# A change to a kernel

A Trainium2 kernel in raw Bass. Each change is traced through the code before it is run; then its result is given, and at the end why.

## The inputs

From the reference program:

~~~python
kernel_name = 'mk_seq_preln_d1_jaxref_r8_38cda3'
_drawn_inputs = setup_inputs
def setup_inputs(seed: int=0):
    np.random.seed(seed)
    _w = jnp.asarray
    def _L0_attn_setup():
        import jax, jax.numpy as jnp
        import numpy as np
        HEADS, D_MODEL, D_V = (16, 128, 64)
        D_K = D_MODEL // HEADS
        key = jax.random.key(seed)
        k1, k2, k3, k4, k5 = jax.random.split(key, 5)
        B, T = (2, 256)
        s = 1.0 / np.sqrt(D_MODEL)
        return {'x': jax.random.normal(k1, (B, T, D_MODEL), dtype=jnp.float32), 'Wq': jax.random.normal(k2, (D_MODEL, HEADS * D_K), dtype=jnp.float32) * s, 'Wk': jax.random.normal(k3, (D_MODEL, HEADS * D_K), dtype=jnp.float32) * s, 'Wv': jax.random.normal(k4, (D_MODEL, HEADS * D_V), dtype=jnp.float32) * s, 'Wo': jax.random.normal(k5, (HEADS * D_V, D_MODEL), dtype=jnp.float32) * (1.0 / np.sqrt(HEADS * D_V))}
    _L0_attn_in = _L0_attn_setup()
    def _L0_ffn_setup():
        import jax, jax.numpy as jnp
        import numpy as np
        NUM_EXPERTS = 8
        EXPERT_CAPACITY = 2.0
        key = jax.random.key(seed)
        k1, k2, k3, k4 = jax.random.split(key, 4)
        B, T, C, H, E = (4, 512, 128, 512, NUM_EXPERTS)
        x = jax.random.normal(k1, (B, T, C), jnp.float32)
        gate_w = jax.random.normal(k2, (C, E), jnp.float32) * 0.02
        w1 = jax.random.normal(k3, (E, C, H), jnp.float32) * 0.02
        w2 = jax.random.normal(k4, (E, H, C), jnp.float32) * 0.02
        return {'x': x, 'gate_w': gate_w, 'w1': w1, 'w2': w2}
    _L0_ffn_in = _L0_ffn_setup()
    _d = {'L0_attn_x': _L0_attn_in['x'], 'L0_attn_Wq': _L0_attn_in['Wq'], 'L0_attn_Wk': _L0_attn_in['Wk'], 'L0_attn_Wv': _L0_attn_in['Wv'], 'L0_attn_Wo': _L0_attn_in['Wo'], 'L0_ffn_gate_w': _L0_ffn_in['gate_w'], 'L0_ffn_w1': _L0_ffn_in['w1'], 'L0_ffn_w2': _L0_ffn_in['w2']}
    _x0 = _d['L0_attn_x']
    _d['L0_attn_x'] = jax.random.normal(jax.random.fold_in(jax.random.key(seed), 1), (16, 256, 128), dtype=_x0.dtype)
    del _x0
    return _d
def setup_inputs(seed=0):
    import zlib
    import numpy as np
    out = dict(_drawn_inputs(seed))
    spreads = {}
    factors = {'L0_ffn_gate_w': 5.358, 'L0_ffn_w1': 4.79, 'L0_ffn_w2': 4.711}
    for name, (base, spread) in spreads.items():
        noise = np.random.default_rng([zlib.crc32(name.encode()), seed]).standard_normal(out[name].shape)
        drawn = base * np.exp(spread * noise) if base else spread * noise
        out[name] = jnp.asarray(drawn.astype(out[name].dtype))
    for name, factor in factors.items():
        out[name] = (out[name] * factor).astype(out[name].dtype)
    return out
~~~

## The kernel

This version passes the check below. Parts that the changes do not touch are left out, as marked.

~~~python
import numpy as np
import concourse.bass as bass
from concourse import mybir
from contextlib import ExitStack
F32 = mybir.dt.float32
F32R = mybir.dt.float32r
BF16 = mybir.dt.bfloat16
U32 = mybir.dt.uint32
ALU = mybir.AluOpType
ACT = mybir.ActivationFunctionType
AX = mybir.AxisListType
P = 128
B, T, D = 16, 256, 128
TB = T // P
H, DK, DV = 16, 8, 64
HG = 4
G = H // HG
ROWS = P // HG
HALF = P // 2
UNITS = B * G
E, FF = 8, 512
CAP = 2 * T // E
HC = FF // P
EPS = 1e-5
MASKED = -1e30
RING = 2
def has(index, n):
    return not isinstance(index, int) or 0 <= index < n
def await_count(engine, sem, count):
    if not isinstance(count, int) or count > 0:
        engine.wait_ge(sem, count)
def bcast(ap, axis, n):
    ap = ap.unsqueeze(axis)
    shape = list(ap.shape)
    shape[axis] = n
    return ap.broadcast_to(shape)
def f32(ap):
    return ap.bitcast(F32)
def block_kernel(nc, x, w_q, w_k, w_v, w_o, gate_w, w1, w2, out):
    x_tiles = x.rearrange("b (t p) d -> p (b t) d", p=P)
    out_tiles = out.rearrange("b (t p) d -> p (b t) d", p=P)
    with ExitStack() as ctx:
        def sb(name, shape, dt=F32, scope=ctx):
            return scope.enter_context(nc.sbuf_tensor(name, shape, dt))
        def sem(name, scope=ctx):
            return scope.enter_context(nc.semaphore(name))
        x_all = sb("x_all", [P, B * TB, D])
        xg_hi = sb("xg_hi", [P, B * TB, D], F32R)
        xg_lo = sb("xg_lo", [P, B * TB, D], F32R)
        gate_logit = sb("gate_logit", [P, B * TB, E])
        ident = sb("ident", [P, P])
        w1_raw = sb("w1_raw", [P, E, FF])
        with nc.sbuf_tensor("k_diag_even", [P, G, HG, T], F32R) as k_diag_even:
            pass
        w2_sb = sb("w2_sb", [P, E, HC, D])
        experts_loaded = sem("experts_loaded")
        attention(nc, x_tiles, w_q, w_k, w_v, w_o, gate_w, w1, w2,
                  x_all, xg_hi, xg_lo, gate_logit, ident, w1_raw, w2_sb, k_diag_even, experts_loaded)
        experts(nc, out_tiles, x_all, xg_hi, xg_lo, gate_logit, ident, w1_raw, w2_sb,
                experts_loaded)
def attention(nc, x_tiles, w_q, w_k, w_v, w_o, gate_w, w1, w2,
              x_all, xg_hi, xg_lo, gate_logit, ident, w1_raw, w2_sb, k_diag_even, experts_loaded):
    with ExitStack() as ctx:
        def sb(name, shape, dt=F32):
            return ctx.enter_context(nc.sbuf_tensor(name, shape, dt))
        def ps(name, shape):
            return ctx.enter_context(nc.psum_tensor(name, shape, F32))
        def sem(name):
            return ctx.enter_context(nc.semaphore(name))
# ... lines 70 to 95 left out
        xn2 = sb("xn2", [P, TB, D])
# ... lines 97 to 105 left out
        q_rows = nc.dram_tensor("q_rows", [H, 4, DK, T], F32).ap()
        k_rows = nc.dram_tensor("k_rows", [H, 4, DK, T], F32).ap()
# ... lines 108 to 118 left out
        XPARTS = (0, 1, 4, 8, 12, 16)
# ... lines 120 to 165 left out
        xn2_ready = sem("xn2_ready")
        x2T_done = sem("x2T_done")
        x2T_ready = sem("x2T_ready")
        xg_hi_done = sem("xg_hi_done")
        xg_lo_done = sem("xg_lo_done")
        gate_done = sem("gate_done")
        gate_ready = sem("gate_ready")
        QK_STORES = 16 * 8
        QK_LOADS = 16 * (1 + HG)
        Q_HI, Q_LO = (0, q_rows, (0, 1)), (0, q_rows, (2, 3))
        K_HI, K_LO = (1, k_rows, (0, 2)), (1, k_rows, (1, 3))
        def store_rows(engine, source, rows):
            w, to, copies = rows
            for copy in copies:
                engine.dma_start(to[:, copy, :, :], f32(source[:, w, :])).then_inc(qk_stored, 16)
        def batches(engine, batch):
            for b in range(-2, 4):
                batch(b, b % 2)
            with engine.Fori(2, (B - 2) // 2) as pair:
                for k in range(2):
                    batch(pair * 2 + k, k)
            for b in range(B - 2, B + 3):
                batch(b, b % 2)
        block = ctx.enter_context(nc.Block())
        @block.sync
        def _(sp):
            def load_x(i):
                part = slice(XPARTS[i] * TB, XPARTS[i + 1] * TB)
                sp.dma_start(x_all[:, part, :], x_tiles[:, part, :]).then_inc(x_loaded[i], 16)
            load_x(0)
            sp.dma_start(wqk_raw[:, 0, :], w_q).then_inc(wqk_loaded, 16)
            sp.dma_start(wqk_raw[:, 1, :], w_k).then_inc(wqk_loaded, 16)
            sp.dma_start(wv_raw[:, :], w_v).then_inc(wv_loaded, 16)
            load_x(1)
            sp.dma_start(wo_sb[:, :, :], w_o.rearrange("(c p) n -> p c n", p=P)).then_inc(wo_loaded, 16)
            sp.dma_start(gate_sb[:, :], gate_w).then_inc(wo_loaded, 16)
            for b in range(B):
                sp.wait_ge(qk_hi_done, b + 1)
                await_count(sp, qk_loaded, QK_LOADS * b)
                store_rows(sp, qk_hi, Q_HI)
                if b > 0:
                    store_rows(sp, qk_hi, K_HI)
                sp.wait_ge(qk_lo_done, b + 1)
                store_rows(sp, qk_lo, Q_LO)
                if b > 0:
                    store_rows(sp, qk_lo, K_LO)
                sp.wait_ge(qk_stored, QK_STORES * (b + 1))
                if b < RING:
                    sp.wait_ge(zeroed, b + 1)
                await_count(sp, s1_done, G * (b - 1))
                sp.dma_start(f32(qT[b % RING][:, :, :]),
                             q_rows.rearrange("(j i) r d t -> (i r d) j t", j=G)).then_inc(qk_loaded, 16)
                for i in range(HG):
                    sp.dma_start(f32(k_diag[b % RING][i * ROWS:(i + 1) * ROWS, :, i, :]),
                                 k_rows.rearrange("(j i) r d t -> i (r d) j t", j=G)[i]).then_inc(qk_loaded, 16)
                if b == 0:
                    for i in range(2, len(XPARTS) - 1):
                        load_x(i)
                if b == 1:
                    sp.dma_start(w1_raw[:, :, :], w1.rearrange("e c h -> c e h")).then_inc(experts_loaded, 16)
            sp.wait_ge(s1_done, G * (B - 1))
            sp.dma_start(w2_sb[:, :, :, :], w2.rearrange("e (k p) c -> p e k c", p=P)).then_inc(experts_loaded, 16)
        @block.gpsimd
        def _(pool):
            nc.gpsimd.memset(ident[:, :], 0.0).then_inc(consts, 1)
            nc.gpsimd.memset(ident_bf[:, :], 0.0).then_inc(consts, 1)
            nc.gpsimd.memset(causal[:, :], 0.0).then_inc(consts, 1)
            nc.gpsimd.memset(neg_half[:, :], -0.5)
            nc.gpsimd.memset(eps_sb[:, :], EPS).then_inc(consts, 1)
            pool.wait_ge(consts, 4)
            for m in (ident, ident_bf):
                nc.gpsimd.affine_select(out=m[:, :], in_=m[:, :], compare_op=ALU.not_equal, fill=1.0, base=0,
                                        pattern=[[-1, P]], channel_multiplier=1).then_inc(consts2, 1)
            nc.gpsimd.affine_select(out=causal[:, :], in_=causal[:, :], compare_op=ALU.is_ge, fill=MASKED,
                                    base=0, pattern=[[-1, P]], channel_multiplier=1).then_inc(consts2, 1)
            def zeros_and_masks():
                nc.gpsimd.memset(f32(k_diag[0][:, :, :, :]), 0.0).then_inc(zeroed, 1)
# ... lines 243 to 301 left out
        def _(act):
            act.wait_ge(wqk_loaded, 32)
            for w in range(2):
                nc.scalar.activation(wqk_hi[:, w, :], wqk_raw[:, w, :], ACT.Copy,
                                     scale=(DK ** -0.5 if w == 0 else 1.0)).then_inc(w_hi, 1)
            def exps(r, block_, scores, keys, first, done):
                for i in range(HG):
                    last = nc.scalar.activation(
                        prob[r][:, first + i * keys:first + (i + 1) * keys], scores[:, i, :], ACT.Exp,
                        bias=neg_max[:, r, block_, i:i + 1], accum_out=sums[:, r, block_, i:i + 1])
                last.then_inc(done, 1)
            def batch(b, par):
                for j in range(G):
                    u = b * G + j
                    r1, r2, rm = (j + 1) % RING, j % RING, (j + 1) % RING
                    if has(u + 1, UNITS):
                        act.wait_ge(max0, u + 2)
                        await_count(act, normed, u * 2)
                        exps(r1, 0, s0_ps, P, 0, exp0)
                    if j == 2 and has(b + 2, B):
                        act.wait_ge(xT_done, b + 3)
                        nc.scalar.activation(xT_hi[par][:, :], misc_ps[0][:, 0:T], ACT.Copy).then_inc(xT_hi_done, 1)
                    if j == 3 and has(b + 2, B):
                        act.wait_ge(qk_done, b + 3)
                        await_count(act, qk_stored, QK_STORES * (b + 2))
                        nc.scalar.activation(qk_hi[:, :, :], misc_ps[0][:, :].rearrange("p (a t) -> p a t", a=2),
                                             ACT.Copy).then_inc(qk_hi_done, 1)
                        if isinstance(b, int) and b == -2:
                            act.wait_ge(qk_hi_done, 1)
                            store_rows(act, qk_hi, K_HI)
                            act.wait_ge(wv_loaded, 16)
                            nc.scalar.activation(wv_hi[:, :], wv_raw[:, :], ACT.Copy).then_inc(w_hi, 1)
                            act.wait_ge(qk_lo_done, 1)
                            store_rows(act, qk_lo, K_LO)
                    if has(u - 1, UNITS):
                        act.wait_ge(t_done, (u - 1) * 3 + 1)
                        await_count(act, ctx_done, u - 2)
                        nc.scalar.activation(probT[rm][:, 0:512], t_ps[rm][:, :], ACT.Copy).then_inc(t_act, 1)
                    if has(u + 1, UNITS):
                        act.wait_ge(max1, u + 2)
                        exps(r1, 1, s1_ps, T, HG * P, exp1)
                    if has(u - 1, UNITS):
                        act.wait_ge(t_done, (u - 1) * 3 + 2)
                        nc.scalar.activation(probT[rm][:, 512:1024], t_ps[1 - rm][:, :], ACT.Copy).then_inc(t_act, 1)
                    if has(u + 2, UNITS):
                        w, q = u + 2, (j + 2) % G
                        vb = par if j < 2 else 1 - par
                        act.wait_ge(v_done, w + 1)
                        await_count(act, ctx_done, w - q - G)
                        nc.scalar.activation(v_sb[vb][:, q % 2, (q // 2) * 512:(q // 2 + 1) * 512],
                                             misc_ps[0][:, :], ACT.Copy).then_inc(v_ready, 1)
                    if j == 1 and has(b - 2, B):
                        act.wait_ge(xn2_ready, b - 1)
                        nc.scalar.activation(xg_hi[:, bass.ds((b - 2) * TB, TB), :], xn2[:, :, :],
                                             ACT.Copy).then_inc(xg_hi_done, 1)
            batches(act, batch)
        @block.vector
        def _(dve):
            def norm_stats(src, bn, mv, bn_done, bn_count, stats_done):
                nc.vector.memset(holds_wait[:, :], 0.0)
                for tb in range(TB):
                    last = nc.vector.bn_stats(bn[:, tb, :], src(tb))
                last.then_inc(bn_done, 1)
                dve.wait_ge(bn_done, bn_count)
                nc.vector.memset(holds_wait[:, :], 0.0)
                for tb in range(TB):
                    last = nc.vector.bn_aggr(mv[:, tb, :], bn[:, tb, :])
                last.then_inc(stats_done, 1)
            def norm(dst, src, mv, rstd, done):
                for tb in range(TB):
                    last = nc.vector.tensor_scalar(dst[:, tb, :], src(tb), mv[:, tb, 0:1], rstd[:, tb:tb + 1],
                                                   ALU.subtract, ALU.mult)
                last.then_inc(done, 1)
            def split_qk_weights():
                dve.wait_ge(w_hi, 2)
                nc.vector.scalar_tensor_tensor(out=wqk_lo[:, 0, :], in0=wqk_raw[:, 0, :], scalar=DK ** -0.5,
                                               in1=f32(wqk_hi[:, 0, :]), op0=ALU.mult, op1=ALU.subtract).then_inc(w_lo, 1)
                nc.vector.tensor_tensor(wqk_lo[:, 1, :], wqk_raw[:, 1, :], f32(wqk_hi[:, 1, :]),
                                        ALU.subtract).then_inc(w_lo, 1)
            def batch(b, par):
                for j in range(G):
# ... lines 383 to 415 left out
                    if j == 0 and has(b - 2, B):
                        dve.wait_ge(rstd2_done, b - 1)
                        await_count(dve, x2T_done, b - 2)
                        await_count(dve, xg_lo_done, b - 2)
                        norm(xn2, lambda tb: x_all[:, (b - 2) * TB + tb, :], mv2, rstd2, xn2_ready)
                    if j == 0 and has(b - 3, B):
                        dve.wait_ge(gate_done, b - 2)
# ... lines 423 to 428 left out
                    if j == 2 and has(b + 2, B):
                        dve.wait_ge(xT_hi_done, b + 3)
                        nc.vector.tensor_tensor(xT_lo[par][:, :], misc_ps[0][:, 0:T], f32(xT_hi[par][:, :]),
                                                ALU.subtract).then_inc(xT_ready, 1)
                    if j == 3 and has(b + 2, B):
                        dve.wait_ge(qk_hi_done, b + 3)
                        nc.vector.tensor_tensor(qk_lo[:, :, :], misc_ps[0][:, :].rearrange("p (a t) -> p a t", a=2),
                                                f32(qk_hi[:, :, :]), ALU.subtract).then_inc(qk_lo_done, 1)
                        if isinstance(b, int) and b == -2:
                            dve.wait_ge(w_hi, 3)
                            nc.vector.tensor_tensor(wv_lo[:, :], wv_raw[:, :], f32(wv_hi[:, :]), ALU.subtract).then_inc(w_lo, 1)
                    if j == 2 and has(b - 2, B):
                        dve.wait_ge(xg_hi_done, b - 1)
                        tiles = bass.ds((b - 2) * TB, TB)
                        nc.vector.tensor_tensor(xg_lo[:, tiles, :], xn2[:, :, :], f32(xg_hi[:, tiles, :]),
                                                ALU.subtract).then_inc(xg_lo_done, 1)
                    if has(u - 2, UNITS):
                        dve.wait_ge(ctx_done, u - 1)
                        await_count(dve, wo_done, u - 3)
# ... lines 448 to 463 left out
            def split_product(out_, w_h, w_l, x_h, x_l):
                nc.tensor.matmul(out_, w_h, x_h, start=True, stop=False)
                nc.tensor.matmul(out_, w_h, x_l, start=False, stop=False)
                return nc.tensor.matmul(out_, w_l, x_h, start=False, stop=True)
# ... lines 468 to 594 left out
                        nc.tensor.matmul(s0_ps[:, :, :], qT[kb][:, q, 0:P], k_diag[kb][:, q, :, 0:P], start=False, stop=True,
                                         skip_group_check=True).then_inc(s0_done, 1)
            batches(pe, batch)
def experts(nc, out_tiles, x_all, xg_hi, xg_lo, gate_logit, ident, w1_raw, w2_sb, experts_loaded):
    with ExitStack() as ctx:
        def sb(name, shape, dt=F32):
            return ctx.enter_context(nc.sbuf_tensor(name, shape, dt))
        def ps(name, shape):
            return ctx.enter_context(nc.psum_tensor(name, shape, F32))
        def sem(name):
            return ctx.enter_context(nc.semaphore(name))
        TILES = B * TB
        EP = E // 2
        QB = 4
        LB = 2
        LOADS = B // LB
        STEPS = range(-4, B + 2)
        LAST = B - QB
        w1_hi = sb("w1_hi", [P, E, FF], F32R)
        w1_lo = sb("w1_lo", [P, E, FF], F32R)
# ... lines 615 to 619 left out
        left = sb("left", [P, T])
        top8 = sb("top8", [P, CAP // 8, 8])
        top_at = sb("top_at", [P, CAP // 8, 8], U32)
        tok_row = sb("tok_row", [P, CAP], BF16)
        tok_twice = sb("tok_twice", [P, 2, CAP])
        prob_twice = sb("prob_twice", [P, 2, CAP])
        slot_tok = sb("slot_tok", [P, EP, B])
        slot_prob = sb("slot_prob", [P, EP, B])
        tok_no = sb("tok_no", [P, TB])
        col_no = sb("col_no", [P, T], BF16)
        toks = [sb(f"toks{r}", [P, LB, E * CAP], BF16) for r in range(RING)]
        pick = [sb(f"pick{r}", [P, TB, E * CAP], F32R) for r in range(RING)]
        xin_hi = [sb(f"xin_hi{r}", [P, E, QB, CAP], F32R) for r in range(RING)]
        xin_lo = [sb(f"xin_lo{r}", [P, E, QB, CAP], F32R) for r in range(RING)]
        hT = [w1_raw[:, r * EP:(r + 1) * EP, :].rearrange("p (h a) (k n) -> p h (a k) n", h=2, n=QB * CAP)
              for r in range(RING)]
        y_sb = [sb(f"y_sb{r}", [P, QB, D]) for r in range(RING)]
        y_parts = [sb(f"y_parts{r}", [P, QB, EP, 2, D], F32R) for r in range(RING)]
        place = [sb(f"place{r}", [P, EP, T], F32R) for r in range(RING)]
        tok_rows = nc.dram_tensor("tok_rows", [P, CAP], BF16).ap()
        pick_hi_ps = [ps(f"pick_hi_ps{r}", [P, E, CAP]) for r in range(RING)]
        pick_lo_ps = [ps(f"pick_lo_ps{r}", [P, E, CAP]) for r in range(RING)]
        h_ps = [ps(f"h_ps{r}", [P, 2, QB * CAP]) for r in range(RING)]
        y_ps = ps("y_ps", [P, QB, D])
        out_ps = ps("out_ps", [P, TB, 2, D])
        last_place = [part[:, :, :].rearrange("p t (a n) -> p (t a) n", a=2) for part in pick]
        last_out_ps = [to[:, :, :].rearrange("p (t a e) s -> p t a (e s)", t=TB, a=2)
                       for to in (*pick_hi_ps, *pick_lo_ps)]
        def out_ps_of(b):
            return out_ps[:, :, :, :] if b < LAST else last_out_ps[b - LAST]
        def place_of(b):
            return place[b % RING][:, :, :] if b < B - RING else last_place[b % RING]
        numbered = sem("numbered")
        route = sem("route")
        weight_done = sem("weight_done")
        probsT_done = sem("probsT_done")
        rounds = sem("rounds")
        found = sem("found")
        row_ready = sem("row_ready")
        row_stored = sem("row_stored")
        toks_loaded = [sem(f"toks_loaded{i}") for i in range(LOADS)]
        twice_ready = sem("twice_ready")
        twiceT_done = sem("twiceT_done")
        slots_ready = sem("slots_ready")
        w1_hi_done = sem("w1_hi_done")
        w1_ready = sem("w1_ready")
        pick_ready = sem("pick_ready")
        pick_done = sem("pick_done")
        xin_hi_ready = sem("xin_hi_ready")
        xin_lo_ready = sem("xin_lo_ready")
        h_done = sem("h_done")
# ... lines 671 to 680 left out
        block = ctx.enter_context(nc.Block())
        @block.sync
        def _(sp):
            sp.wait_ge(row_ready, 1)
            sp.dma_start(tok_rows, tok_row[:, :]).then_inc(row_stored, 16)
            sp.wait_ge(row_stored, 16)
            rows = tok_rows.rearrange("(b e) s -> b (e s)", e=E)
            for i in range(LOADS):
                await_count(sp, pick_ready, (i - 1) * LB)
                sp.dma_start(toks[i % RING][:, :, :],
                             bcast(rows[i * LB:(i + 1) * LB, :], 0, P)).then_inc(toks_loaded[i], 16)
            with sp.Fori(0, B) as b:
                sp.wait_ge(out_ready, b + 1)
                sp.dma_start(out_tiles[:, bass.ds(b * TB, TB), :], x_all[:, bass.ds(b * TB, TB), :]).then_inc(stored, 16)
            sp.wait_ge(stored, 16 * B)
        @block.gpsimd
        def _(pool):
            nc.gpsimd.iota(tok_no[:, :], pattern=[[P, TB]], base=0, channel_multiplier=1,
                           allow_small_or_imprecise_dtypes=True).then_inc(numbered, 1)
            nc.gpsimd.iota(col_no[:, :], pattern=[[1, T]], base=0, channel_multiplier=0,
                           allow_small_or_imprecise_dtypes=True).then_inc(numbered, 1)
            pool.wait_ge(experts_loaded, 32)
            for ep in range(EP):
                pair = slice(2 * ep, 2 * ep + 2)
                pool.wait_ge(w1_hi_done, ep + 1)
                nc.gpsimd.tensor_tensor(w1_lo[:, pair, :], w1_raw[:, pair, :], f32(w1_hi[:, pair, :]),
                                        ALU.subtract).then_inc(w1_ready, 1)
            for m in range(B):
                parts = y_parts[m // QB % RING]
                pool.wait_ge(y_hi_ready, m + 1)
                nc.gpsimd.tensor_tensor(parts[:, :, m % EP, 1, :], y_sb[m % RING][:, :, :],
                                        f32(parts[:, :, m % EP, 0, :]), ALU.subtract).then_inc(y_lo_ready, 1)
        @block.scalar
        def _(act):
            act.wait_ge(route, 2)
            nc.scalar.activation(shifted[:, :, :], shifted[:, :, :], ACT.Exp).then_inc(weight_done, 1)
            act.wait_ge(experts_loaded, 32)
            for ep in range(EP):
                pair = slice(2 * ep, 2 * ep + 2)
                nc.scalar.activation(w1_hi[:, pair, :], w1_raw[:, pair, :], ACT.Copy).then_inc(w1_hi_done, 1)
            def split_y(m):
                act.wait_ge(y_ready, m + 1)
                await_count(act, out_done, (m // QB - 1) * QB)
                nc.scalar.activation(y_parts[m // QB % RING][:, :, m % EP, 0, :], y_sb[m % RING][:, :, :],
                                     ACT.Copy).then_inc(y_hi_ready, 1)
            for n in STEPS:
                b = n + 4
                if has(b, B):
                    act.wait_ge(pick_done, b + 1)
                    await_count(act, h_done, (b // QB - 1) * 16)
                    nc.scalar.activation(xin_hi[b // QB % RING][:, :, b % QB, :], pick_hi_ps[b % RING][:, :, :],
                                         ACT.Copy).then_inc(xin_hi_ready, 1)
                m = n - 2
                if has(n, B):
                    if n < RING:
                        act.wait_ge(w1_ready, EP // RING * (n + 1))
                    await_count(act, y_done, n - 1)
                    for k in range(4):
                        if k == 2 and has(m, B):
                            split_y(m)
                        act.wait_ge(h_done, 4 * n + k + 1)
                        nc.scalar.activation(hT[n % RING][:, k // 2, 2 * (k % 2):2 * (k % 2) + 2, :],
                                             h_ps[k % 2][:, :, :], ACT.Gelu).then_inc(h_ready, 1)
                elif has(m, B):
                    split_y(m)
        @block.vector
        def _(dve):
# ... lines 748 to 764 left out
            for k in range(CAP // 8):
# ... lines 766 to 769 left out
                if k < CAP // 8 - 1:
                    dve.wait_ge(found, k + 1)
                    nc.vector.match_replace(out=left[:, :], in_to_replace=top8[:, k, :], in_values=left[:, :],
                                            imm_value=-1.0).then_inc(rounds, 1)
            dve.wait_ge(found, CAP // 8)
            at = top_at[:, :, :].rearrange("p k s -> p (k s)")
            nc.vector.tensor_copy(tok_row[:, :], at).then_inc(row_ready, 1)
            nc.vector.tensor_copy(tok_twice[:, :, :], bcast(at, 1, 2)).then_inc(twice_ready, 1)
            nc.vector.tensor_copy(prob_twice[:, :, :],
                                  bcast(top8[:, :, :].rearrange("p k s -> p (k s)"), 1, 2)).then_inc(twice_ready, 1)
            dve.wait_ge(twiceT_done, 1)
            for to, source in ((slot_tok, h_ps[1][:, 0, 0:P]), (slot_prob, h_ps[1][:, 0, P:2 * P])):
                by_pair = source.rearrange("p (b ep h) -> p h ep b", b=B, h=2)
                for half in range(2):
                    rows = slice(half * CAP, (half + 1) * CAP)
                    nc.vector.tensor_copy(to[rows, :, :], by_pair[rows, half, :, :]).then_inc(slots_ready, 1)
            dve.wait_ge(numbered, 2)
            def picks(b):
                if has(b, B):
                    if b % LB == 0:
                        dve.wait_ge(toks_loaded[b // LB], 16)
                    await_count(dve, pick_done, b - 1)
                    for tb in range(TB):
                        last = nc.vector.tensor_scalar(pick[b % RING][:, tb, :], toks[b // LB % RING][:, b % LB, :],
                                                       tok_no[:, tb:tb + 1], None, ALU.is_equal)
                    last.then_inc(pick_ready, 1)
            def placing(b):
                for ep in range(EP):
                    last = nc.vector.tensor_scalar(place_of(b)[:, ep, :], col_no[:, :],
                                                   slot_tok[:, ep, b:b + 1], None, ALU.is_equal)
                last.then_inc(place_ready, 1)
            def add_out(b):
                tiles = slice(b * TB, (b + 1) * TB)
                dve.wait_ge(out_done, b + 1)
                nc.vector.tensor_tensor(x_all[:, tiles, :], out_ps_of(b)[:, :, 0, :], x_all[:, tiles, :],
                                        ALU.add).then_inc(out_hi_added, 1)
                dve.wait_ge(out_hi_added, b + 1)
                nc.vector.tensor_tensor(x_all[:, tiles, :], out_ps_of(b)[:, :, 1, :], x_all[:, tiles, :],
                                        ALU.add).then_inc(out_ready, 1)
            picks(0)
            for n in STEPS:
                picks(n + 5)
                b = n + 4
                if has(b, B):
                    dve.wait_ge(pick_done, b + 1)
                    await_count(dve, h_done, (b // QB - 1) * 16)
                    nc.vector.tensor_copy(xin_lo[b // QB % RING][:, :, b % QB, :], pick_lo_ps[b % RING][:, :, :]).then_inc(xin_lo_ready, 1)
                b = n - 5
                if has(b, LAST):
                    add_out(b)
# ... lines 820 to 822 left out
                    placing(b)
                b = n
                if B - RING <= b < B:
                    dve.wait_ge(pick_done, B)
                    placing(b)
                m = n - 1
                if has(m, B):
                    if m == 0:
                        dve.wait_ge(slots_ready, 4)
                    dve.wait_ge(y_done, m + 1)
                    await_count(dve, y_lo_ready, m - 1)
# ... lines 834 to 839 left out
        def _(pe):
            def out_product(b, pairs):
                for tb in range(TB):
                    for ep in pairs:
                        last = nc.tensor.matmul(out_ps_of(b)[:, tb, :, :], place_of(b)[:, ep, tb * P:(tb + 1) * P],
                                                y_parts[b // QB % RING][:, b % QB, ep, :, :],
                                                start=(ep == 0 and (b < LAST or tb == 0)), stop=(ep == EP - 1),
                                                skip_group_check=b >= LAST)
                return last
# ... lines 849 to 854 left out
            nc.tensor.transpose(h_ps[1][:, 0, P:2 * P], prob_twice[:, :, :].rearrange("p h s -> p (h s)"),
                                ident[:, :]).then_inc(twiceT_done, 1)
            for n in STEPS:
                b = n + 4
                if has(b, B):
                    pe.wait_ge(pick_ready, b + 1)
                    await_count(pe, xin_hi_ready, b - 1)
                    await_count(pe, xin_lo_ready, b - 1)
                    for part, to in ((xg_hi, pick_hi_ps[b % RING]), (xg_lo, pick_lo_ps[b % RING])):
                        for tb in range(TB):
                            last = nc.tensor.matmul(to[:, :, :], part[:, b * TB + tb, :], pick[b % RING][:, tb, :],
                                                    start=(tb == 0), stop=(tb == TB - 1))
                    last.then_inc(pick_done, 1)
                if has(n, B):
                    if n == 0:
                        pe.wait_ge(slots_ready, 4)
                    if n < EP:
                        pe.wait_ge(w1_ready, n + 1)
                    quarter = n // QB
                    pe.wait_ge(xin_hi_ready, (quarter + 1) * QB)
                    pe.wait_ge(xin_lo_ready, (quarter + 1) * QB)
                    for k in range(4):
                        e = 2 * (n % EP) + k // 2
                        await_count(pe, h_ready, 4 * n + k - 1)
                        for c in range(2):
                            hidden = slice((2 * (k % 2) + c) * P, (2 * (k % 2) + c + 1) * P)
                            xh = xin_hi[quarter % RING][:, e, :, :].rearrange("p b s -> p (b s)")
                            xl = xin_lo[quarter % RING][:, e, :, :].rearrange("p b s -> p (b s)")
                            to = h_ps[k % 2][:, c, :]
                            nc.tensor.matmul(to, w1_hi[:, e, hidden], xh, start=True, stop=False)
                            nc.tensor.matmul(to, w1_hi[:, e, hidden], xl, start=False, stop=False)
                            last = nc.tensor.matmul(to, w1_lo[:, e, hidden], xh, start=False, stop=True)
                        last.then_inc(h_done, 1)
                b = n - 5
                if has(b, LAST):
                    pe.wait_ge(place_ready, b + 1)
                    pe.wait_ge(y_lo_ready, (b // QB + 1) * EP)
                    await_count(pe, out_ready, b)
                    out_product(b, range(EP)).then_inc(out_done, 1)
                m = n - 1
                if has(m, B):
# ... lines 896 to 914 left out
INPUTS = ["L0_attn_x", "L0_attn_Wq", "L0_attn_Wk", "L0_attn_Wv", "L0_attn_Wo",
          "L0_ffn_gate_w", "L0_ffn_w1", "L0_ffn_w2"]
def kernel(**inputs):
# ... lines 918 to 921 left out
    for name in INPUTS:
        a = np.ascontiguousarray(inputs[name])
        arrays[f"in_{name}"] = a
        aps.append(nc.dram_tensor(f"in_{name}", a.shape, mybir.dt.from_np(a.dtype), kind="ExternalInput").ap())
    result = nc.dram_tensor("out_0", [B, T, D], F32, kind="ExternalOutput").ap()
# ... lines 927 to 930 left out
~~~

## The check

Each version is built for the chip and then run in the instruction-level simulator with its race detector on. The run must end, and the outputs must be finite and agree with the reference within bounds. A version can fail by a data race, a semaphore race, a deadlock, NaN or inf, wrong values, a read of memory that it has not written, or a refusal by the build. The simulator fills memory that was never written with NaN and refuses most reads of bytes that still belong to an earlier tile. The race detector takes semaphore waits and drains, with what follows from them, as order. Queue order serves between TensorE's matmuls and transposes, except in the row-tile case below; on another engine it does not order a compute instruction's write after an earlier compute instruction's read, whatever the distance. It also counts as data races, when nothing orders them, two engines on one PSUM bank and 32-partition quadrant, reads included; two matmuls from different row tiles of one tiling mode into one bank and quadrant; and two Pool instructions in which different Q7 cores both read or both write the same 16 partitions, the cores being counted from each operand's start partition. A wait on an engine's compute instruction covers its earlier compute instructions. Most reads of SBUF or PSUM bytes last written under another tensor's name are refused, padding included.

## Change 1, to the kernel above

~~~diff
--- before.py
+++ after.py
@@ -45,8 +45,6 @@
         def sem(name, scope=ctx):
             return scope.enter_context(nc.semaphore(name))
         x_all = sb("x_all", [P, B * TB, D])
-        xg_hi = sb("xg_hi", [P, B * TB, D], F32R)
-        xg_lo = sb("xg_lo", [P, B * TB, D], F32R)
         gate_logit = sb("gate_logit", [P, B * TB, E])
         ident = sb("ident", [P, P])
         w1_raw = sb("w1_raw", [P, E, FF])
@@ -54,12 +52,14 @@
             pass
         w2_sb = sb("w2_sb", [P, E, HC, D])
         experts_loaded = sem("experts_loaded")
+        xn2_stored = sem("xn2_stored")
+        xn2_rows = nc.dram_tensor("xn2_rows", [B * T, D], F32).ap()
         attention(nc, x_tiles, w_q, w_k, w_v, w_o, gate_w, w1, w2,
-                  x_all, xg_hi, xg_lo, gate_logit, ident, w1_raw, w2_sb, k_diag_even, experts_loaded)
-        experts(nc, out_tiles, x_all, xg_hi, xg_lo, gate_logit, ident, w1_raw, w2_sb,
-                experts_loaded)
+                  x_all, xn2_rows, gate_logit, ident, w1_raw, w2_sb, k_diag_even, experts_loaded, xn2_stored)
+        experts(nc, out_tiles, x_all, xn2_rows, gate_logit, ident, w1_raw, w2_sb,
+                experts_loaded, xn2_stored)
 def attention(nc, x_tiles, w_q, w_k, w_v, w_o, gate_w, w1, w2,
-              x_all, xg_hi, xg_lo, gate_logit, ident, w1_raw, w2_sb, k_diag_even, experts_loaded):
+              x_all, xn2_rows, gate_logit, ident, w1_raw, w2_sb, k_diag_even, experts_loaded, xn2_stored):
     with ExitStack() as ctx:
         def sb(name, shape, dt=F32):
             return ctx.enter_context(nc.sbuf_tensor(name, shape, dt))
@@ -166,8 +166,6 @@
         xn2_ready = sem("xn2_ready")
         x2T_done = sem("x2T_done")
         x2T_ready = sem("x2T_ready")
-        xg_hi_done = sem("xg_hi_done")
-        xg_lo_done = sem("xg_lo_done")
         gate_done = sem("gate_done")
         gate_ready = sem("gate_ready")
         QK_STORES = 16 * 8
@@ -199,7 +197,13 @@
             load_x(1)
             sp.dma_start(wo_sb[:, :, :], w_o.rearrange("(c p) n -> p c n", p=P)).then_inc(wo_loaded, 16)
             sp.dma_start(gate_sb[:, :], gate_w).then_inc(wo_loaded, 16)
+            def store_tokens(b):
+                sp.wait_ge(xn2_ready, b + 1)
+                sp.dma_start(xn2_rows[b * T:(b + 1) * T, :].rearrange("(t p) d -> p t d", p=P),
+                             xn2[:, :, :]).then_inc(xn2_stored, 16)
             for b in range(B):
+                if b >= 4:
+                    store_tokens(b - 4)
                 sp.wait_ge(qk_hi_done, b + 1)
                 await_count(sp, qk_loaded, QK_LOADS * b)
                 store_rows(sp, qk_hi, Q_HI)
@@ -223,8 +227,12 @@
                         load_x(i)
                 if b == 1:
                     sp.dma_start(w1_raw[:, :, :], w1.rearrange("e c h -> c e h")).then_inc(experts_loaded, 16)
+            store_tokens(B - 4)
             sp.wait_ge(s1_done, G * (B - 1))
             sp.dma_start(w2_sb[:, :, :, :], w2.rearrange("e (k p) c -> p e k c", p=P)).then_inc(experts_loaded, 16)
+            for b in range(B - 3, B):
+                store_tokens(b)
+            sp.wait_ge(xn2_stored, 16 * B)
         @block.gpsimd
         def _(pool):
             nc.gpsimd.memset(ident[:, :], 0.0).then_inc(consts, 1)
@@ -350,10 +358,6 @@
                         await_count(act, ctx_done, w - q - G)
                         nc.scalar.activation(v_sb[vb][:, q % 2, (q // 2) * 512:(q // 2 + 1) * 512],
                                              misc_ps[0][:, :], ACT.Copy).then_inc(v_ready, 1)
-                    if j == 1 and has(b - 2, B):
-                        act.wait_ge(xn2_ready, b - 1)
-                        nc.scalar.activation(xg_hi[:, bass.ds((b - 2) * TB, TB), :], xn2[:, :, :],
-                                             ACT.Copy).then_inc(xg_hi_done, 1)
             batches(act, batch)
         @block.vector
         def _(dve):
@@ -416,7 +420,7 @@
                     if j == 0 and has(b - 2, B):
                         dve.wait_ge(rstd2_done, b - 1)
                         await_count(dve, x2T_done, b - 2)
-                        await_count(dve, xg_lo_done, b - 2)
+                        await_count(dve, xn2_stored, (b - 2) * 16)
                         norm(xn2, lambda tb: x_all[:, (b - 2) * TB + tb, :], mv2, rstd2, xn2_ready)
                     if j == 0 and has(b - 3, B):
                         dve.wait_ge(gate_done, b - 2)
@@ -437,11 +441,6 @@
                         if isinstance(b, int) and b == -2:
                             dve.wait_ge(w_hi, 3)
                             nc.vector.tensor_tensor(wv_lo[:, :], wv_raw[:, :], f32(wv_hi[:, :]), ALU.subtract).then_inc(w_lo, 1)
-                    if j == 2 and has(b - 2, B):
-                        dve.wait_ge(xg_hi_done, b - 1)
-                        tiles = bass.ds((b - 2) * TB, TB)
-                        nc.vector.tensor_tensor(xg_lo[:, tiles, :], xn2[:, :, :], f32(xg_hi[:, tiles, :]),
-                                                ALU.subtract).then_inc(xg_lo_done, 1)
                     if has(u - 2, UNITS):
                         dve.wait_ge(ctx_done, u - 1)
                         await_count(dve, wo_done, u - 3)
@@ -595,7 +594,7 @@
                         nc.tensor.matmul(s0_ps[:, :, :], qT[kb][:, q, 0:P], k_diag[kb][:, q, :, 0:P], start=False, stop=True,
                                          skip_group_check=True).then_inc(s0_done, 1)
             batches(pe, batch)
-def experts(nc, out_tiles, x_all, xg_hi, xg_lo, gate_logit, ident, w1_raw, w2_sb, experts_loaded):
+def experts(nc, out_tiles, x_all, xn2_rows, gate_logit, ident, w1_raw, w2_sb, experts_loaded, xn2_stored):
     with ExitStack() as ctx:
         def sb(name, shape, dt=F32):
             return ctx.enter_context(nc.sbuf_tensor(name, shape, dt))
@@ -606,9 +605,8 @@
         TILES = B * TB
         EP = E // 2
         QB = 4
-        LB = 2
-        LOADS = B // LB
-        STEPS = range(-4, B + 2)
+        GATHERS = 3
+        STEPS = range(-1, B + 2)
         LAST = B - QB
         w1_hi = sb("w1_hi", [P, E, FF], F32R)
         w1_lo = sb("w1_lo", [P, E, FF], F32R)
@@ -620,51 +618,48 @@
         left = sb("left", [P, T])
         top8 = sb("top8", [P, CAP // 8, 8])
         top_at = sb("top_at", [P, CAP // 8, 8], U32)
-        tok_row = sb("tok_row", [P, CAP], BF16)
         tok_twice = sb("tok_twice", [P, 2, CAP])
         prob_twice = sb("prob_twice", [P, 2, CAP])
         slot_tok = sb("slot_tok", [P, EP, B])
         slot_prob = sb("slot_prob", [P, EP, B])
-        tok_no = sb("tok_no", [P, TB])
+        row_base = sb("row_base", [P, EP, B])
+        slot_row = sb("slot_row", [P, EP, B], U32)
         col_no = sb("col_no", [P, T], BF16)
-        toks = [sb(f"toks{r}", [P, LB, E * CAP], BF16) for r in range(RING)]
-        pick = [sb(f"pick{r}", [P, TB, E * CAP], F32R) for r in range(RING)]
-        xin_hi = [sb(f"xin_hi{r}", [P, E, QB, CAP], F32R) for r in range(RING)]
-        xin_lo = [sb(f"xin_lo{r}", [P, E, QB, CAP], F32R) for r in range(RING)]
+        xs = [sb(f"xs{r}", [P, QB, D]) for r in range(GATHERS)]
+        xin_hi = [sb(f"xin_hi{r}", [P, 2, QB, CAP], F32R) for r in range(RING)]
+        xin_lo = [sb(f"xin_lo{r}", [P, 2, QB, CAP], F32R) for r in range(RING)]
         hT = [w1_raw[:, r * EP:(r + 1) * EP, :].rearrange("p (h a) (k n) -> p h (a k) n", h=2, n=QB * CAP)
               for r in range(RING)]
         y_sb = [sb(f"y_sb{r}", [P, QB, D]) for r in range(RING)]
         y_parts = [sb(f"y_parts{r}", [P, QB, EP, 2, D], F32R) for r in range(RING)]
-        place = [sb(f"place{r}", [P, EP, T], F32R) for r in range(RING)]
-        tok_rows = nc.dram_tensor("tok_rows", [P, CAP], BF16).ap()
-        pick_hi_ps = [ps(f"pick_hi_ps{r}", [P, E, CAP]) for r in range(RING)]
-        pick_lo_ps = [ps(f"pick_lo_ps{r}", [P, E, CAP]) for r in range(RING)]
+        place = [sb(f"place{r}", [P, EP, T], F32R) for r in range(2 * RING)]
+        xin_ps = ps("xin_ps", [P, QB, 2 * CAP])
         h_ps = [ps(f"h_ps{r}", [P, 2, QB * CAP]) for r in range(RING)]
         y_ps = ps("y_ps", [P, QB, D])
         out_ps = ps("out_ps", [P, TB, 2, D])
-        last_place = [part[:, :, :].rearrange("p t (a n) -> p (t a) n", a=2) for part in pick]
-        last_out_ps = [to[:, :, :].rearrange("p (t a e) s -> p t a (e s)", t=TB, a=2)
-                       for to in (*pick_hi_ps, *pick_lo_ps)]
+        last_ps = [ps(f"last_ps{i}", [P, TB, 2, D]) for i in range(QB - 1)]
         def out_ps_of(b):
-            return out_ps[:, :, :, :] if b < LAST else last_out_ps[b - LAST]
+            if b < LAST:
+                return out_ps[:, :, :, :]
+            if b < B - 1:
+                return last_ps[b - LAST][:, :, :, :]
+            return xin_ps[:, :, :].rearrange("p (t a) d -> p t a d", t=TB)
         def place_of(b):
-            return place[b % RING][:, :, :] if b < B - RING else last_place[b % RING]
+            return place[b % RING if b < B - RING else b % RING + RING][:, :, :]
         numbered = sem("numbered")
         route = sem("route")
         weight_done = sem("weight_done")
         probsT_done = sem("probsT_done")
         rounds = sem("rounds")
         found = sem("found")
-        row_ready = sem("row_ready")
-        row_stored = sem("row_stored")
-        toks_loaded = [sem(f"toks_loaded{i}") for i in range(LOADS)]
+        rows_ready = sem("rows_ready")
+        gathered = [sem(f"gathered{r}") for r in range(GATHERS)]
         twice_ready = sem("twice_ready")
         twiceT_done = sem("twiceT_done")
         slots_ready = sem("slots_ready")
         w1_hi_done = sem("w1_hi_done")
         w1_ready = sem("w1_ready")
-        pick_ready = sem("pick_ready")
-        pick_done = sem("pick_done")
+        xin_done = sem("xin_done")
         xin_hi_ready = sem("xin_hi_ready")
         xin_lo_ready = sem("xin_lo_ready")
         h_done = sem("h_done")
@@ -681,21 +676,13 @@
         block = ctx.enter_context(nc.Block())
         @block.sync
         def _(sp):
-            sp.wait_ge(row_ready, 1)
-            sp.dma_start(tok_rows, tok_row[:, :]).then_inc(row_stored, 16)
-            sp.wait_ge(row_stored, 16)
-            rows = tok_rows.rearrange("(b e) s -> b (e s)", e=E)
-            for i in range(LOADS):
-                await_count(sp, pick_ready, (i - 1) * LB)
-                sp.dma_start(toks[i % RING][:, :, :],
-                             bcast(rows[i * LB:(i + 1) * LB, :], 0, P)).then_inc(toks_loaded[i], 16)
             with sp.Fori(0, B) as b:
                 sp.wait_ge(out_ready, b + 1)
                 sp.dma_start(out_tiles[:, bass.ds(b * TB, TB), :], x_all[:, bass.ds(b * TB, TB), :]).then_inc(stored, 16)
             sp.wait_ge(stored, 16 * B)
         @block.gpsimd
         def _(pool):
-            nc.gpsimd.iota(tok_no[:, :], pattern=[[P, TB]], base=0, channel_multiplier=1,
+            nc.gpsimd.iota(row_base[:, :, :], pattern=[[0, EP], [T, B]], base=0, channel_multiplier=0,
                            allow_small_or_imprecise_dtypes=True).then_inc(numbered, 1)
             nc.gpsimd.iota(col_no[:, :], pattern=[[1, T]], base=0, channel_multiplier=0,
                            allow_small_or_imprecise_dtypes=True).then_inc(numbered, 1)
@@ -705,7 +692,20 @@
                 pool.wait_ge(w1_hi_done, ep + 1)
                 nc.gpsimd.tensor_tensor(w1_lo[:, pair, :], w1_raw[:, pair, :], f32(w1_hi[:, pair, :]),
                                         ALU.subtract).then_inc(w1_ready, 1)
+            def gathers(n):
+                if has(n, B):
+                    await_count(pool, xin_done, n - GATHERS + 1)
+                    for q in range(QB):
+                        b = n // QB * QB + q
+                        nc.gpsimd.indirect_dma_start(
+                            xs[n % GATHERS][:, q, :], None, xn2_rows,
+                            bass.IndirectOffsetOnAxis(ap=slot_row[:, n % EP, b:b + 1], axis=0)).then_inc(gathered[n % GATHERS], 16)
+            pool.wait_ge(xn2_stored, 16 * B)
+            pool.wait_ge(rows_ready, 1)
+            for n in range(GATHERS):
+                gathers(n)
             for m in range(B):
+                gathers(m + GATHERS)
                 parts = y_parts[m // QB % RING]
                 pool.wait_ge(y_hi_ready, m + 1)
                 nc.gpsimd.tensor_tensor(parts[:, :, m % EP, 1, :], y_sb[m % RING][:, :, :],
@@ -724,11 +724,11 @@
                 nc.scalar.activation(y_parts[m // QB % RING][:, :, m % EP, 0, :], y_sb[m % RING][:, :, :],
                                      ACT.Copy).then_inc(y_hi_ready, 1)
             for n in STEPS:
-                b = n + 4
-                if has(b, B):
-                    act.wait_ge(pick_done, b + 1)
-                    await_count(act, h_done, (b // QB - 1) * 16)
-                    nc.scalar.activation(xin_hi[b // QB % RING][:, :, b % QB, :], pick_hi_ps[b % RING][:, :, :],
+                w = n + 1
+                if has(w, B):
+                    act.wait_ge(xin_done, w + 1)
+                    await_count(act, h_done, 4 * (w - 1))
+                    nc.scalar.activation(xin_hi[w % RING][:, :, :, :], xin_ps[:, :, :].rearrange("p b (h s) -> p h b s", h=2),
                                          ACT.Copy).then_inc(xin_hi_ready, 1)
                 m = n - 2
                 if has(n, B):
@@ -773,7 +773,6 @@
                                             imm_value=-1.0).then_inc(rounds, 1)
             dve.wait_ge(found, CAP // 8)
             at = top_at[:, :, :].rearrange("p k s -> p (k s)")
-            nc.vector.tensor_copy(tok_row[:, :], at).then_inc(row_ready, 1)
             nc.vector.tensor_copy(tok_twice[:, :, :], bcast(at, 1, 2)).then_inc(twice_ready, 1)
             nc.vector.tensor_copy(prob_twice[:, :, :],
                                   bcast(top8[:, :, :].rearrange("p k s -> p (k s)"), 1, 2)).then_inc(twice_ready, 1)
@@ -784,15 +783,8 @@
                     rows = slice(half * CAP, (half + 1) * CAP)
                     nc.vector.tensor_copy(to[rows, :, :], by_pair[rows, half, :, :]).then_inc(slots_ready, 1)
             dve.wait_ge(numbered, 2)
-            def picks(b):
-                if has(b, B):
-                    if b % LB == 0:
-                        dve.wait_ge(toks_loaded[b // LB], 16)
-                    await_count(dve, pick_done, b - 1)
-                    for tb in range(TB):
-                        last = nc.vector.tensor_scalar(pick[b % RING][:, tb, :], toks[b // LB % RING][:, b % LB, :],
-                                                       tok_no[:, tb:tb + 1], None, ALU.is_equal)
-                    last.then_inc(pick_ready, 1)
+            dve.wait_ge(slots_ready, 2)
+            nc.vector.tensor_tensor(slot_row[:, :, :], slot_tok[:, :, :], row_base[:, :, :], ALU.add).then_inc(rows_ready, 1)
             def placing(b):
                 for ep in range(EP):
                     last = nc.vector.tensor_scalar(place_of(b)[:, ep, :], col_no[:, :],
@@ -806,14 +798,13 @@
                 dve.wait_ge(out_hi_added, b + 1)
                 nc.vector.tensor_tensor(x_all[:, tiles, :], out_ps_of(b)[:, :, 1, :], x_all[:, tiles, :],
                                         ALU.add).then_inc(out_ready, 1)
-            picks(0)
             for n in STEPS:
-                picks(n + 5)
-                b = n + 4
-                if has(b, B):
-                    dve.wait_ge(pick_done, b + 1)
-                    await_count(dve, h_done, (b // QB - 1) * 16)
-                    nc.vector.tensor_copy(xin_lo[b // QB % RING][:, :, b % QB, :], pick_lo_ps[b % RING][:, :, :]).then_inc(xin_lo_ready, 1)
+                w = n + 1
+                if has(w, B):
+                    dve.wait_ge(xin_hi_ready, w + 1)
+                    await_count(dve, h_done, 4 * (w - 1))
+                    nc.vector.tensor_tensor(xin_lo[w % RING][:, :, :, :], xin_ps[:, :, :].rearrange("p b (h s) -> p h b s", h=2),
+                                            f32(xin_hi[w % RING][:, :, :, :]), ALU.subtract).then_inc(xin_lo_ready, 1)
                 b = n - 5
                 if has(b, LAST):
                     add_out(b)
@@ -823,7 +814,6 @@
                     placing(b)
                 b = n
                 if B - RING <= b < B:
-                    dve.wait_ge(pick_done, B)
                     placing(b)
                 m = n - 1
                 if has(m, B):
@@ -855,31 +845,27 @@
             nc.tensor.transpose(h_ps[1][:, 0, P:2 * P], prob_twice[:, :, :].rearrange("p h s -> p (h s)"),
                                 ident[:, :]).then_inc(twiceT_done, 1)
             for n in STEPS:
-                b = n + 4
-                if has(b, B):
-                    pe.wait_ge(pick_ready, b + 1)
-                    await_count(pe, xin_hi_ready, b - 1)
-                    await_count(pe, xin_lo_ready, b - 1)
-                    for part, to in ((xg_hi, pick_hi_ps[b % RING]), (xg_lo, pick_lo_ps[b % RING])):
-                        for tb in range(TB):
-                            last = nc.tensor.matmul(to[:, :, :], part[:, b * TB + tb, :], pick[b % RING][:, tb, :],
-                                                    start=(tb == 0), stop=(tb == TB - 1))
-                    last.then_inc(pick_done, 1)
+                w = n + 1
+                if has(w, B):
+                    pe.wait_ge(gathered[w % GATHERS], 16 * QB * (w // GATHERS + 1))
+                    await_count(pe, xin_lo_ready, w)
+                    for q in range(QB):
+                        last = nc.tensor.transpose(xin_ps[:, q, :], xs[w % GATHERS][:, q, :], ident[:, :])
+                    last.then_inc(xin_done, 1)
                 if has(n, B):
                     if n == 0:
                         pe.wait_ge(slots_ready, 4)
                     if n < EP:
                         pe.wait_ge(w1_ready, n + 1)
-                    quarter = n // QB
-                    pe.wait_ge(xin_hi_ready, (quarter + 1) * QB)
-                    pe.wait_ge(xin_lo_ready, (quarter + 1) * QB)
+                    pe.wait_ge(xin_hi_ready, n + 1)
+                    pe.wait_ge(xin_lo_ready, n + 1)
                     for k in range(4):
                         e = 2 * (n % EP) + k // 2
                         await_count(pe, h_ready, 4 * n + k - 1)
                         for c in range(2):
                             hidden = slice((2 * (k % 2) + c) * P, (2 * (k % 2) + c + 1) * P)
-                            xh = xin_hi[quarter % RING][:, e, :, :].rearrange("p b s -> p (b s)")
-                            xl = xin_lo[quarter % RING][:, e, :, :].rearrange("p b s -> p (b s)")
+                            xh = xin_hi[n % RING][:, k // 2, :, :].rearrange("p b s -> p (b s)")
+                            xl = xin_lo[n % RING][:, k // 2, :, :].rearrange("p b s -> p (b s)")
                             to = h_ps[k % 2][:, c, :]
                             nc.tensor.matmul(to, w1_hi[:, e, hidden], xh, start=True, stop=False)
                             nc.tensor.matmul(to, w1_hi[:, e, hidden], xl, start=False, stop=False)
~~~

### Trace

1. Hunks in order.
- Top level: `xg_hi`, `xg_lo` go; semaphore `xn2_stored` and DRAM `xn2_rows` [4096, 128] arrive, and both signatures change.
- Attention sems: `xg_hi_done`, `xg_lo_done` go.
- SP: `store_tokens(b)` sends `xn2` to DRAM, with an end wait of 256.
- ACT and DVE: the two copies into xg go; the `norm` guard becomes `xn2_stored`.
- Experts constants and tensors: `GATHERS = 3`, `STEPS` from -1; `toks`, `pick`, `tok_row`, `tok_no` go; `xs`, `row_base`, `slot_row` come; `xin_*` shrink; `place` has four slots.
- PSUM: `xin_ps` and three `last_ps` replace four pick banks.
- Experts semaphores: `rows_ready`, `gathered[3]`, `xin_done` replace the row and pick ones.
- SP: the row reload goes. Pool: an iota changes, and indirect gathers are added.
- ACT, DVE, PE: hi/lo split of transposed rows, one unit ahead of the hidden layer.

2. Space. xg frees 2 x 16 KiB. In experts, xin falls from 32 to 8 KiB, pick (8) and toks (4) go, xs adds 6 and place adds 8. The total shrinks. PSUM: `xin_ps` 4x128x4 = 2 KiB, `h_ps` 2 banks, `y_ps` 1, `out_ps` 1, `last_ps` 3: exactly 8 banks.

3. Can `xn2` be overwritten under a store? DVE in batch b waits `xn2_stored` for `(b - 2) * 16`, then norms token batch b-2. For b=2 the count is 0 and is skipped; b=3 waits 16, which is store 0; b=17 waits 240, stores 0..14. Store k is issued only after `xn2_ready` k+1, and that norm waited for all k earlier stores. Hence one store is in flight at a time, and each 16 belongs to one DMA. The Trainium skill on DMA says that only the full 16 shows data landed, and that two in-flight DMAs sharing a semaphore spoil the count; that case does not arise.

4. Does SP's order close a cycle? DVE batch b needs store b-3, issued at the head of SP iteration b+1. That requires iteration b finished: `qk_hi_done` b+1 and `qk_lo_done` b+1 (ACT and DVE batch b-2, j=3), plus `s1_done` 4(b-1), whose scores belong to units through batch b-2. The store itself needs `xn2_ready` b-2, from DVE batch b-1, j=0. All lie earlier than DVE batch b. Tail: store 12 needs ready 13 (DVE batch 14) and precedes batch 15's wait for 208. `s1_done` 60 then precedes store 13, needed by batch 16. ACT batch b at j=3 waits for stores of SP iteration b+1, whose head needs only DVE batch b-1. No cycle appears.

5. Removed waits: ACT on `xn2_ready`, DVE on `xg_hi_done` and `xg_lo_done`. DVE's own reads of `mv2` in `norm` may have been ordered before the next stats write through ACT. Other carriers remain: `x2T_done` is waited before the next norm, and `ctx_done` is waited every j. PE's wait on `xn2_ready` and the stats placement are in left-out lines of `batch`, so this remains a small residual.

6. Row numbers. `slot_tok[h*64+s, ep, b]` holds the token of expert 2ep+h. `row_base` steps [[0,4],[256,16]], giving 256b, at most 3840. The sum is at most 4095, exact in fp32 and written as U32. `store_tokens` writes row b*256 + t*128 + p, the token order of `x_tiles`. The inputs of the add are ready: `numbered` 2 covers the iotas and `slots_ready` 2 covers the two `slot_tok` copies, the first two issued.

7. Gathers. Pool waits `xn2_stored` 256 and `rows_ready` 1 before reading either. For n=5: slot_row column ep=1, b=4..7, into `xs[2]`, after `xin_done` 3, meaning unit 2 has been transposed out of slot 2. Each slot semaphore gets 4 x 16 = 64 per use; PE waits 64 for w=2, 128 for w=5, 384 for w=15. The second round starts only after PE consumed the first, so counts do not mix. Indirect DMA belongs to GpSimd, and the dtype is unchanged.

8. Transpose and split. PE waits `xin_lo_ready` w, then writes four 128x128 fp32 blocks filling `xin_ps`. ACT waits `xin_done` w+1 and reads; DVE waits `xin_hi_ready` w+1 and reads the same bank afterwards. The engines are serialized on the bank. The view `p b (h s) -> p h b s` gives three free dims, matching the contiguous output [2,4,64]; the skill on the vector engine calls tensor_tensor's form three 3-D patterns, which three free dims fit if the partition is separate, as the SBUF notes describe. GpSimd touches no PSUM here.

9. Ring of xin. Writing slot w%2 needs unit w-2 consumed: `h_done` 4(w-1). w=2 waits 4, which is unit 0. PE reads `xin_hi[n % 2][:, k//2]` while e = 2(n%4)+k//2: the right half. It waits n+1 on both halves. Last: n=15 waits 16.

10. Is there a cycle in experts? Step -1: PE transposes unit 0, ACT splits, DVE subtracts. Step n: PE transposes n+1 before h(n); ACT splits n+1 before its gelus; DVE needs only that ACT copy and h(n-1). Pool at m waits `xin_done` m+1, from PE step m-1, then `y_hi_ready`. The initial `w1_lo` work precedes the gathers but needs only ACT and the loads. `rows_ready` needs `twiceT_done`, issued before PE's step loop. It closes.

11. Does `xin_ps` as the output of b=15 collide with unit 15's split? Transpose 15 is in PE step 14, DVE's last read in DVE step 14. The final product lines are left out. However, `place_of(15)` is written at DVE step 15, after that read in DVE's program, and the product must have it ready. Moreover `add_out(10)` precedes that placing and waits `out_done` 11, which PE issues in step 15 after waiting `xin_lo_ready` 16. So any properly guarded product of b=15 follows the read; the ACT read is before the DVE read through `xin_hi_ready`.

12. Place slots: 14 and 15 use `place[2]` and `place[3]`, with no earlier user, so dropping `pick_done` B loses no guard. Batches 0..13 keep slots 0 and 1 as before. `start=(... tb == 0)` for b>=12 clears one whole bank; each of these b has its own bank, with tb 1 overwriting cleared columns.

13. Names: no printed line still uses `pick`, `toks` or `xg`. The early transposes use `h_ps`, and PE waits `slots_ready` 4 before reusing it.

14. Weighing: no fault was found. The riskiest new access is PE's product for b=15 into `xin_ps`, closed by `xin_lo_ready` 16 and the placing at DVE step 15. The residual is in left-out `batch` lines that might have leaned on `xg_hi_done`; a data race would be the likeliest failure. The forecast is a pass.

Verdict before the run: it passes the check (chance of passing: 77 in 100).

### Result

The version passed the check. It also gave the right result on a Trainium2 chip.

## Why change 1 passed

A near version failed with a data race:

~~~text
RaceCondition: Single-core race (core 0)
WRITE(w1_lo) without proper synchronization with prior op READ(xn2) that updates xn2_stored to 256, but this WRITE only waited on xn2_stored >= 240. The prior op is SDMA packets on HWDGE queue of SP (qSPDynamicHW) engines 0,1,2,3,4,5,6,7,8,9,10,11,12,13,14,15 (#231 on engine 0).
Prior Instruction I-379 :  SP DMACopy wait:S[xn2_ready]>=16 out=[dt.float32@xn2_rows_set+491520:[[128, 128], [16384, 2], [1, 128]]] in=[dt.float32@xn2_set:[[256, 128], [128, 2], [1, 128]]] queue=qSPDynamicHW mode=Copy oob_is_err=True cce_op=AluOpType.bypass single_packet=False ant_dge_precooked=True  update:S[xn2_stored]+=16
[cut]
~~~

From that version to this one:

~~~diff
--- before.py
+++ after.py
@@ -233,4 +233,5 @@
             for b in range(B - 3, B):
                 store_tokens(b)
+            sp.wait_ge(xn2_stored, 16 * B)
         @block.gpsimd
         def _(pool):
@@ -702,8 +703,8 @@
             pool.wait_ge(xn2_stored, 16 * B)
             pool.wait_ge(rows_ready, 1)
-            for n in range(GATHERS - 1):
+            for n in range(GATHERS):
                 gathers(n)
             for m in range(B):
-                gathers(m + GATHERS - 1)
+                gathers(m + GATHERS)
                 parts = y_parts[m // QB % RING]
                 pool.wait_ge(y_hi_ready, m + 1)
~~~

The easy place to break is the hand-over of `xn2` bytes at the end of attention. `xn2` belongs to attention's scope, so its SBUF bytes can go to an experts tensor. `store_tokens` now makes a DMA the last reader. `norm` waits for `(b - 2) * 16`, at most 240 at b=17, which covers stores 0 to 14 but not store 15.

The line `sp.wait_ge(xn2_stored, 16 * B)`, last in attention's SP program, waits for 256, so store 15 has finished reading before experts begins.

The near version lacks that line. Its message names the read: I-379 waits `xn2_ready` >= 16 and writes at offset 491520 = 15 * 256 * 128, so it is store 15. The later write is to `w1_lo`, "only waited on xn2_stored >= 240". The only printed writer of `w1_lo` is Pool's `tensor_tensor`. Pool's own wait for 256 stands after that loop, just before the gathers, and protects `xn2_rows` but not the reused bytes.

The rule is in the check and the message: between a DMA and a Pool instruction, only semaphore waits and drains, with what follows from them, give order. The Trainium skill on DMA agrees that the completion semaphore at its full count is what shows a DMA done; the block's end did not stand in for it in the near run.

The trace in hindsight. The forecast was right, but the trace missed the deciding place. Step 1 noted "an end wait of 256", and step 3 counted 240 for stores 0..14, yet asked only whether the next `norm` could overwrite `xn2`. No step asked who takes those bytes after attention.

Step 14 is false in "The riskiest new access is PE's product for b=15 into `xin_ps`": the near run shows it is store 15's read of `xn2` against the `w1_lo` write. Step 5 is false in "`ctx_done` is waited every j": `has(u - 2, UNITS)` allows only u = 2 to 65, so j = 2 and 3 of batch 16, and all later batches, have no such wait.

Steps 5 and 11 leaned on left-out lines; the pass settles both for the simulator.

To carry over. When a change makes a DMA the last reader of a scoped SBUF tensor, check that its final completion count, not the ring guard's smaller one, is waited for before the next scope writes reused bytes.
